# A change to a kernel

A Trainium2 kernel in Tile for eight cores. Each change is traced through the code before it is run; then its result is given, and at the end why.

## The inputs

From the reference program:

~~~python
kernel_name = 'mk_prb_d1_jaxref_r8_114a4e'
~~~

The reference program's inputs, by name, type and shape, before any split over the cores:

~~~text
L0_attn_x: bfloat16 [4, 512, 256]
L0_attn_wq: bfloat16 [256, 2048]
L0_attn_w_down: bfloat16 [256, 128]
L0_attn_w_up: bfloat16 [128, 4096]
L0_attn_wo: bfloat16 [2048, 256]
L0_ffn_gate_w: bfloat16 [8, 256]
L0_ffn_w1: bfloat16 [8, 256, 176]
L0_ffn_w2: bfloat16 [8, 176, 256]
L0_ffn_w3: bfloat16 [8, 256, 176]
L0_ffn_sw1: bfloat16 [256, 176]
L0_ffn_sw2: bfloat16 [176, 256]
L0_ffn_sw3: bfloat16 [256, 176]
~~~

## The kernel

This version passes the check below.

~~~python
import numpy as np
import ml_dtypes
import concourse.bass as bass
import concourse.tile as tile
from concourse import mybir
from concourse.masks import make_identity
from concourse.kernels.custom_comms.operand import get_peer_info
from concourse.libnrt import ArmIdentity
BF = mybir.dt.bfloat16
F32 = mybir.dt.float32
U32 = mybir.dt.uint32
ACTF = mybir.ActivationFunctionType
ALU = mybir.AluOpType
ET = mybir.EngineType
def input_shard_spec():
    return {
        "L0_attn_x": (("core_a", "core_b"), None, None),
        "L0_attn_wq": (None, "hbm"),
        "L0_attn_w_up": (None, "hbm"),
        "L0_attn_wo": ("hbm", None),
        "L0_ffn_w1": ("hbm", None, None),
        "L0_ffn_w3": ("hbm", None, None),
        "L0_ffn_w2": ("hbm", None, None),
        "L0_ffn_sw1": (None, "hbm"),
        "L0_ffn_sw3": (None, "hbm"),
        "L0_ffn_sw2": ("hbm", None),
    }
def rope_tables():
    inv = 1.0 / 10000.0 ** (np.arange(0, 128, 2, dtype=np.float32) / np.float32(128))
    ang = np.arange(512, dtype=np.float32)[:, None] * inv[None, :].astype(np.float32)
    cos = np.cos(ang).T
    sin = np.sin(ang).T
    cos = np.concatenate([cos, cos], 0).astype(ml_dtypes.bfloat16)
    sin = np.concatenate([sin, sin], 0).astype(ml_dtypes.bfloat16)
    return np.ascontiguousarray(np.stack([cos, sin, -sin], 1))
def kernel(tc, ins, outs):
    nc = tc.nc
    x = ins["L0_attn_x"]
    out = outs[0]
    pid = nc.vector.partition_id()
    cs_dram = nc.inline_tensor(rope_tables(), name="rope_cs")
    from contextlib import ExitStack
    with ExitStack() as st:
        cpool = st.enter_context(tc.sbuf_pool(name="const", bufs=1))
        wpool = st.enter_context(tc.sbuf_pool(name="weights", bufs=1))
        apool = st.enter_context(tc.sbuf_pool(name="acts", bufs=1))
        rpool = st.enter_context(tc.sbuf_pool(name="rope", bufs=2))
        ppool = st.enter_context(tc.sbuf_pool(name="probs", bufs=2))
        opool = st.enter_context(tc.sbuf_pool(name="onorm", bufs=3))
        psp = st.enter_context(tc.psum_pool(name="ps", bufs=8))
        def smt():
            return psp.tile([128, 512], F32, name="bank")
        x_sb = apool.tile([128, 4, 256], BF, name="x_sb")
        xv = x.rearrange("b (i p) d -> p (b i) d", p=128)
        nc.sync.dma_start(x_sb[:, 0:2, :], xv[:, 0:2, :])
        nc.scalar.dma_start(x_sb[:, 2:4, :], xv[:, 2:4, :])
        wd = wpool.tile([128, 2, 128], BF, name="wd")
        nc.sync.dma_start(wd[:], ins["L0_attn_w_down"].rearrange("(p k) c -> p k c", k=2))
        gw_sb = wpool.tile([8, 256], BF, name="gw_sb")
        nc.sync.dma_start(gw_sb[:], ins["L0_ffn_gate_w"][:, :])
        wup = wpool.tile([128, 8, 2, 128], BF, name="wup")
        nc.sync.dma_start(wup[:].rearrange("p h s c -> p (h s c)"), ins["L0_attn_w_up"][:, :])
        wq = wpool.tile([128, 2, 1024], BF, name="wq")
        nc.sync.dma_start(wq[:], ins["L0_attn_wq"].rearrange("(p k) c -> p k c", k=2))
        cs = wpool.tile([128, 3, 512], BF, name="cs")
        nc.sync.dma_start(cs[:], cs_dram[:, :, :])
        w1 = wpool.tile([128, 4, 2, 176], BF, name="w1")
        w3 = wpool.tile([128, 4, 2, 176], BF, name="w3")
        sw1 = wpool.tile([128, 2, 88], BF, name="sw1")
        sw3 = wpool.tile([128, 2, 88], BF, name="sw3")
        nc.sync.dma_start(w1[:], ins["L0_ffn_w1"].rearrange("e (p k) h -> p e k h", k=2))
        nc.sync.dma_start(w3[:], ins["L0_ffn_w3"].rearrange("e (p k) h -> p e k h", k=2))
        nc.sync.dma_start(sw1[:], ins["L0_ffn_sw1"].rearrange("(p k) h -> p k h", k=2))
        nc.sync.dma_start(sw3[:], ins["L0_ffn_sw3"].rearrange("(p k) h -> p k h", k=2))
        wo = wpool.tile([128, 8, 256], BF, name="wo")
        nc.sync.dma_start(wo[:], ins["L0_attn_wo"].rearrange("(h p) d -> p h d", p=128))
        w2 = wpool.tile([128, 7, 256], BF, name="w2")
        w2f = ins["L0_ffn_w2"].rearrange("e h d -> (e h) d")
        sw2 = ins["L0_ffn_sw2"]
        nc.gpsimd.memset(w2[:, 6, :], 0.0)
        nc.sync.dma_start(w2[:, 0:5, :], w2f[0:640, :].rearrange("(j p) d -> p j d", p=128))
        nc.sync.dma_start(w2[0:64, 5, :], w2f[640:704, :])
        nc.sync.dma_start(w2[64:128, 5, :], sw2[0:64, :])
        nc.sync.dma_start(w2[0:24, 6, :], sw2[64:88, :])
        scr = cpool.tile([128, 2], F32, name="scr")
        nc.vector.memset(scr[:], 1.0)
        nc.scalar.activation(scr[:, 0:1], scr[:, 1:2], ACTF.Sqrt)
        ident = cpool.tile([128, 128], BF, name="ident")
        make_identity(nc, ident[:])
        warm = cpool.tile([128, 512], BF, name="warm")
        nc.gpsimd.memset(warm[:], 0.0)
        wps = smt()
        def warmup(n):
            for _ in range(n):
                nc.tensor.matmul(wps[:], lhsT=warm[:, 0:128], rhs=warm[:], start=True, stop=True)
        warmup(3)
        ones = cpool.tile([128, 128], BF, name="ones")
        nc.vector.memset(ones[:], 1.0)
        iota8 = cpool.tile([128, 8], F32, name="iota8")
        nc.gpsimd.iota(iota8[:], pattern=[[1, 8]], base=0, channel_multiplier=0, allow_small_or_imprecise_dtypes=True)
        iown = cpool.tile([128, 4], F32, name="iown")
        nc.vector.tensor_copy(iown[:], iota8[:, bass.ds((pid % 2) * 4, 4)])
        ckv1 = apool.tile([128, 4, 129], BF, name="ckv1")
        nc.vector.memset(ckv1[:, :, 128:129], 1.0)
        def tr_x(src, dst, eng):
            v = src[:].rearrange("p i (d k) -> p i k d", k=2)
            for h in range(2):
                ps = smt()
                pb = ps[:].bitcast(BF)[:, 0:512].rearrange("p (k t) -> p k t", k=2)
                for i in range(2):
                    for k in range(2):
                        nc.tensor.transpose(pb[:, k, i * 128 : (i + 1) * 128], v[:, 2 * h + i, k, :], ident[:])
                eng[h](dst[:, :, h * 256 : h * 256 + 256], pb)
        xT = apool.tile([128, 2, 512], BF, name="xT")
        tr_x(x_sb, xT, [nc.scalar.copy, nc.scalar.copy])
        warmup(4)
        stats = apool.tile([128, 4, 6], F32, name="stats")
        mv = apool.tile([128, 4, 2], F32, name="mv")
        for i in range(4):
            nc.vector.bn_stats(stats[:, i, :], x_sb[:, i, :])
            nc.vector.bn_aggr(mv[:, i, :], stats[:, i, :])
        vare = apool.tile([128, 4], F32, name="vare")
        nc.vector.tensor_scalar(vare[:], mv[:, :, 1], 1e-5, None, ALU.add)
        sd = apool.tile([128, 4], F32, name="sd")
        nc.scalar.activation(sd[:], vare[:], ACTF.Sqrt)
        rstd = apool.tile([128, 4], F32, name="rstd")
        nc.vector.reciprocal(rstd[:], sd[:])
        xn = apool.tile([128, 4, 256], BF, name="xn")
        for i in range(4):
            nc.vector.tensor_scalar(xn[:, i, :], x_sb[:, i, :], mv[:, i, 0:1], rstd[:, i : i + 1], ALU.subtract, ALU.mult)
        scr2 = cpool.tile([128, 1], F32, name="scr2")
        nc.scalar.activation(scr2[:], sd[:, 0:1], ACTF.Exp, scale=-1.0)
        xnT = apool.tile([128, 2, 512], BF, name="xnT")
        tr_x(xn, xnT, [nc.vector.tensor_copy, nc.vector.tensor_copy])
        gwT = apool.tile([128, 2, 8], BF, name="gwT")
        gps = smt()
        gpb = gps[:].bitcast(BF)[:, 0:16].rearrange("p (k e) -> p k e", k=2)
        gv = gw_sb[:].rearrange("e (d k) -> e k d", k=2)
        for k in range(2):
            nc.tensor.transpose(gpb[:, k, :], gv[:, k, :], ident[0:8, 0:8])
        nc.vector.tensor_copy(gwT[:], gpb)
        lps = smt()
        for k in range(2):
            nc.tensor.matmul(lps[:, 32:40], lhsT=ones[:], rhs=gwT[:, k, :], start=(k == 0), stop=(k == 1))
        for i in range(4):
            for k in range(2):
                nc.tensor.matmul(
                    lps[:, i * 8 : i * 8 + 8], lhsT=xT[:, k, i * 128 : (i + 1) * 128], rhs=gwT[:, k, :], start=(k == 0), stop=(k == 1)
                )
        mG = apool.tile([128, 4, 8], F32, name="mG")
        nc.vector.tensor_tensor(
            mG[:], lps[:, 32:40].unsqueeze(1).to_broadcast([128, 4, 8]), mv[:, :, 0:1].to_broadcast([128, 4, 8]), ALU.mult
        )
        lg = apool.tile([128, 4, 8], F32, name="lg")
        nc.vector.tensor_tensor(lg[:], lps[:, 0:32].rearrange("p (i e) -> p i e", e=8), mG[:], ALU.subtract)
        lg2 = apool.tile([128, 4, 8], F32, name="lg2")
        nc.vector.tensor_tensor(lg2[:], lg[:], rstd[:].unsqueeze(2).to_broadcast([128, 4, 8]), ALU.mult)
        eg = apool.tile([128, 4, 8], F32, name="eg")
        nc.scalar.activation(eg[:], lg2[:], ACTF.Exp, scale=-1.0)
        nc.vector.tensor_scalar(eg[:], eg[:], 1.0, None, ALU.add)
        sg = apool.tile([128, 4, 8], F32, name="sg")
        nc.vector.reciprocal(sg[:], eg[:])
        mx = apool.tile([128, 4, 8], F32, name="mx")
        mi = apool.tile([128, 4, 8], U32, name="mi")
        for i in range(4):
            nc.vector.max(mx[:, i, :], sg[:, i, :])
            nc.vector.max_index(mi[:, i, :], mx[:, i, :], sg[:, i, :])
        mif = apool.tile([128, 4, 2], F32, name="mif")
        nc.vector.tensor_copy(mif[:], mi[:, :, 0:2])
        den = apool.tile([128, 4], F32, name="den")
        nc.vector.scalar_tensor_tensor(den[:], mx[:, :, 0], 1e-20, mx[:, :, 1], ALU.add, ALU.add)
        rden = apool.tile([128, 4], F32, name="rden")
        nc.vector.reciprocal(rden[:], den[:])
        wts = apool.tile([128, 4, 2], F32, name="wts")
        nc.vector.scalar_tensor_tensor(
            wts[:], mx[:, :, 0:2], 1.25, rden[:].unsqueeze(2).to_broadcast([128, 4, 2]), ALU.mult, ALU.mult
        )
        eq = apool.tile([128, 4, 2, 4], F32, name="eq")
        nc.vector.tensor_tensor(
            eq[:], iown[:].unsqueeze(1).unsqueeze(1).to_broadcast([128, 4, 2, 4]), mif[:].unsqueeze(3).to_broadcast([128, 4, 2, 4]), ALU.is_equal
        )
        nc.vector.tensor_tensor(eq[:], eq[:], wts[:].unsqueeze(3).to_broadcast([128, 4, 2, 4]), ALU.mult)
        cown = apool.tile([128, 4, 4], F32, name="cown")
        nc.vector.tensor_tensor(cown[:], eq[:, :, 0, :], eq[:, :, 1, :], ALU.add)
        ckvT = apool.tile([128, 512], BF, name="ckvT")
        ps = smt()
        for k in range(2):
            nc.tensor.matmul(ps[:], lhsT=wd[:, k, :], rhs=xnT[:, k, :], start=(k == 0), stop=(k == 1))
        nc.scalar.copy(ckvT[:], ps[:])
        wk = wpool.tile([128, 4, 2, 2, 64], BF, name="wk")
        for s in range(2):
            nc.gpsimd.tensor_copy(wk[:, :, s], wup[:, :, 0, :].rearrange("p (g a) (c s) -> p g s a c", g=4, s=2)[:, :, s])
        wqv = wq[:].rearrange("p k (g c s) -> p k g s c", g=4, s=2)
        cos_b = cs[:, 0:1, :].to_broadcast([128, 2, 512])
        sin_b = cs[:, 1:3, :]
        rot_all = apool.tile([128, 4, 2, 2, 512], BF, name="rot_all")
        kr_all = rot_all[:, :, 0]
        qr_all = rot_all[:, :, 1]
        def rope(g, w, mm):
            raw = rpool.tile([128, 2, 512], BF, name="raw", bufs=4)
            for h in range(2):
                ps = smt()
                mm(ps, h)
                nc.scalar.copy(raw[:, h, :], ps[:])
            A = rpool.tile([128, 2, 512], BF, name="A", bufs=3)
            B = rpool.tile([128, 2, 512], BF, name="B", bufs=3)
            nc.vector.tensor_tensor(A[:], raw[:], cos_b, ALU.mult)
            (nc.vector if g == 0 else nc.gpsimd).tensor_tensor(B[:], raw[:], sin_b, ALU.mult)
            nc.vector.tensor_tensor(rot_all[:, g, w], A[:], B[:, ::-1, :], ALU.add)
        def proj(g):
            def mmq(ps, h):
                for k in range(2):
                    nc.tensor.matmul(ps[:], lhsT=wqv[:, k, g, h, :], rhs=xnT[:, k, :], start=(k == 0), stop=(k == 1))
            def mmk(ps, h):
                nc.tensor.matmul(ps[:], lhsT=wk[:, g, h].rearrange("p a c -> p (a c)"), rhs=ckvT[:], start=True, stop=True)
            rope(g, 1, mmq)
            rope(g, 0, mmk)
        proj(0)
        ps = smt()
        cb = ps[:].bitcast(BF)[:, 0:512].rearrange("p (i c) -> p i c", c=128)
        for i in range(4):
            nc.tensor.transpose(cb[:, i, :], ckvT[:, i * 128 : (i + 1) * 128], ident[:])
        nc.scalar.copy(ckv1[:, :, 0:128], cb)
        gt = apool.tile([128, 4, 896], BF, name="gt")
        nc.gpsimd.memset(gt[:, :, 792:896], 0.0)
        def moe_up(i, c):
            segs = (0, 1) if c == 0 else (2, 3)
            ts = slice(i * 128, (i + 1) * 128)
            hu = []
            for wt, swt in ((w1, sw1), (w3, sw3)):
                ps = smt()
                hu.append(ps)
                for k in range(2):
                    nc.tensor.matmul(
                        ps[:, 0:352].rearrange("p (e h) -> p e h", e=2),
                        lhsT=xnT[:, k, ts],
                        rhs=wt[:, segs[0] : segs[0] + 2, k, :],
                        start=(k == 0),
                        stop=(k == 1),
                    )
                if c == 1:
                    for k in range(2):
                        nc.tensor.matmul(ps[:, 352:440], lhsT=xnT[:, k, ts], rhs=swt[:, k, :], start=(k == 0), stop=(k == 1))
            hps, ups = hu
            width = 352 if c == 0 else 440
            th = opool.tile([128, 440], F32, name="th", bufs=2)
            nc.scalar.activation(th[:, 0:width], hps[:, 0:width], ACTF.Tanh, scale=0.5)
            sl = opool.tile([128, 440], BF, name="sl")
            nc.vector.scalar_tensor_tensor(sl[:, 0:width], th[:, 0:width], 1.0, hps[:, 0:width], ALU.add, ALU.mult)
            for n, e in enumerate(segs):
                nc.vector.scalar_tensor_tensor(
                    gt[:, i, e * 176 : e * 176 + 176],
                    ups[:, n * 176 : n * 176 + 176],
                    cown[:, i, e : e + 1],
                    sl[:, n * 176 : n * 176 + 176],
                    ALU.mult,
                    ALU.mult,
                )
            if c == 1:
                nc.vector.scalar_tensor_tensor(gt[:, i, 704:792], ups[:, 352:440], 0.5, sl[:, 352:440], ALU.mult, ALU.mult)
        gT = apool.tile([128, 7, 512], BF, name="gT")
        def gtr(m):
            w = 128
            ps = smt()
            pb = ps[:].bitcast(BF)[:, 0:512]
            for i in range(4):
                nc.tensor.transpose(pb[0:w, i * 128 : (i + 1) * 128], gt[:, i, m * 128 : m * 128 + w], ident[:])
            (nc.scalar.copy if m % 2 or m > 3 else nc.vector.tensor_copy)(gT[0:w, m, :], pb[0:w, :])
        wvT = wpool.tile([128, 8, 128], BF, name="wvT")
        wvo = wpool.tile([128, 8, 256], BF, name="wvo")
        def wvo_tr():
            ps = smt()
            pb = ps[:].bitcast(BF).rearrange("p (h l) -> p h l", h=8)
            for h in range(8):
                nc.tensor.transpose(pb[:, h, :], wup[:, h, 1, :], ident[:])
            nc.vector.tensor_copy(wvT[:], pb)
        def wvo_mm(g):
            ps = smt()
            pv = ps[:].rearrange("p (b d) -> p b d", d=256)
            for h in range(2):
                nc.tensor.matmul(pv[:, h, :], lhsT=wvT[:, g * 2 + h, :], rhs=wo[:, g * 2 + h, :], start=True, stop=True)
            nc.scalar.copy(wvo[:, g * 2 : g * 2 + 2, :], pv)
        oT = apool.tile([128, 8, 512], BF, name="oT")
        ri_all = apool.tile([128, 4, 4, 2], F32, name="ri_all")
        SCALE = 128.0 ** -0.5
        pts = [None] * 4
        POFF = [0, 512, 1024, 896]
        def scores(g):
            pt = ppool.tile([128, 2, 1280], BF, name="pt")
            pts[g] = pt
            for js in ((0,), (1, 3), (2,)):
                scs = [smt(), smt()]
                o0 = POFF[js[0]]
                n = 0
                for j in js:
                    w = 512 - 128 * j
                    for s in range(2):
                        for a in range(2):
                            pr = slice(a * 64, a * 64 + 64)
                            nc.tensor.matmul(
                                scs[a][:, n : n + w],
                                lhsT=kr_all[pr, g, s, j * 128 : (j + 1) * 128],
                                rhs=qr_all[pr, g, s, j * 128 : 512],
                                start=(s == 0),
                                stop=(s == 1),
                            )
                    n += w
                for a in range(2):
                    nc.scalar.activation(pt[:, a, o0 : o0 + n], scs[a][:, 0:n], ACTF.Exp, scale=SCALE)
                for j in js:
                    dg = pt[:, :, POFF[j] : POFF[j] + 128]
                    nc.gpsimd.affine_select(dg, dg, pattern=[[0, 2], [1, 128]], compare_op=ALU.is_ge, fill=0.0, base=0, channel_multiplier=-1)
        def attv(g, i):
            pt = pts[g]
            av = smt()
            for a in range(2):
                for j in range(i + 1):
                    c0 = POFF[j] + (i - j) * 128
                    nc.tensor.matmul(
                        av[:, a * 129 : a * 129 + 129],
                        lhsT=pt[:, a, c0 : c0 + 128],
                        rhs=ckv1[:, j, :],
                        start=(j == 0),
                        stop=(j == i),
                    )
            avv = av[:, 0:258].rearrange("p (a c) -> p a c", c=129)
            ri = ri_all[:, g, i, :]
            nc.vector.reciprocal(ri, avv[:, :, 128])
            on = opool.tile([128, 2, 128], BF, name="on")
            nc.vector.tensor_tensor(on[:], avv[:, :, 0:128], ri.unsqueeze(2).to_broadcast([128, 2, 128]), ALU.mult)
            ab = av[:].bitcast(BF)[:, 768:1024].rearrange("p (a t) -> p a t", a=2)
            for a in range(2):
                nc.tensor.transpose(ab[:, a, :], on[:, a, :], ident[:])
            nc.scalar.copy(oT[:, 2 * g : 2 * g + 2, i * 128 : (i + 1) * 128], ab)
        base = apool.tile([128, 4, 256], F32, name="base")
        part = apool.tile([128, 4, 256], BF, name="part")
        pos = [None] * 4
        def out_a(i):
            po = smt()
            pos[i] = po
            ts = slice(i * 128, (i + 1) * 128)
            for m in range(7):
                w = 128
                nc.tensor.matmul(po[:, 0:256], lhsT=gT[0:w, m, ts], rhs=w2[0:w, m, :], start=(m == 0), stop=(m == 6))
        def out_base(i):
            nc.vector.scalar_tensor_tensor(base[:, i, :], x_sb[:, i, :], 0.5, pos[i][:, 0:256], ALU.mult, ALU.add)
        def out_b(i):
            po = smt()
            ts = slice(i * 128, (i + 1) * 128)
            for h in range(8):
                nc.tensor.matmul(po[:, 0:256], lhsT=oT[:, h, ts], rhs=wvo[:, h, :], start=(h == 0), stop=(h == 7))
            nc.vector.tensor_tensor(part[:, i, :], base[:, i, :], po[:, 0:256], ALU.add)
        def safe_attention():
            with tc.For_i(0, 4) as g:
                with tc.For_i(0, 4) as i:
                    ql = opool.tile([128, 2, 128], BF, name="ql")
                    nc.vector.tensor_copy(ql[:], qr_all[:, bass.ds(g, 1), :, bass.ds(i * 128, 128)].rearrange("p o s t -> p (o s) t"))
                    kl = opool.tile([128, 2, 512], BF, name="kl")
                    nc.vector.tensor_copy(kl[:], kr_all[:, bass.ds(g, 1), :, :].rearrange("p o s t -> p (o s) t"))
                    sc = smt()
                    av = smt()
                    for a in range(2):
                        pr = slice(a * 64, a * 64 + 64)
                        for s in range(2):
                            nc.tensor.matmul(
                                sc[:],
                                lhsT=ql[pr, s, :],
                                rhs=kl[pr, s, :],
                                start=(s == 0),
                                stop=(s == 1),
                            )
                        sf = rpool.tile([128, 512], F32, name="sf")
                        nc.vector.tensor_tensor(sf[:], sc[:], negm[:, bass.ds(384 - i * 128, 512)], ALU.add)
                        nm = opool.tile([128, 1], F32, name="nm")
                        nc.vector.reduce_max(nm[:], sf[:], axis=mybir.AxisListType.X)
                        nc.vector.tensor_scalar(nm[:], nm[:], -SCALE, None, ALU.mult)
                        pf = opool.tile([128, 512], BF, name="pf")
                        nc.scalar.activation(pf[:], sf[:], ACTF.Exp, bias=nm[:], scale=SCALE)
                        tb = sc[:].bitcast(BF)
                        for j in range(4):
                            nc.tensor.transpose(tb[:, j * 128 : (j + 1) * 128], pf[:, j * 128 : (j + 1) * 128], ident[:])
                        pT = opool.tile([128, 512], BF, name="pT")
                        nc.vector.tensor_copy(pT[:], tb[:, 0:512])
                        for j in range(4):
                            nc.tensor.matmul(
                                av[:, 0:129], lhsT=pT[:, j * 128 : (j + 1) * 128], rhs=ckv1[:, j, :], start=(j == 0), stop=(j == 3)
                            )
                        rs = opool.tile([128, 1], F32, name="rs")
                        nc.vector.reciprocal(rs[:], av[:, 128:129])
                        o1 = opool.tile([128, 128], BF, name="o1")
                        nc.vector.tensor_scalar(o1[:], av[:, 0:128], rs[:], None, ALU.mult)
                        ob = av[:].bitcast(BF)[:, 768:896]
                        nc.tensor.transpose(ob, o1[:], ident[:])
                        nc.vector.tensor_copy(oT[:, bass.ds(g * 2 + a, 1), bass.ds(i * 128, 128)].rearrange("p o t -> p (o t)"), ob)
        moe_up(0, 0)
        moe_up(0, 1)
        proj(1)
        scores(0)
        moe_up(1, 0)
        moe_up(1, 1)
        proj(2)
        wvo_tr()
        scores(1)
        for i in range(4):
            attv(0, i)
        moe_up(2, 0)
        moe_up(2, 1)
        proj(3)
        wvo_mm(0)
        wvo_mm(1)
        wvo_mm(2)
        wvo_mm(3)
        scores(2)
        for i in range(4):
            attv(1, i)
        moe_up(3, 0)
        moe_up(3, 1)
        scores(3)
        negm = cpool.tile([128, 896], F32, name="negm")
        nc.gpsimd.memset(negm[:], 0.0)
        nc.gpsimd.affine_select(negm[:], negm[:], pattern=[[-1, 896]], compare_op=ALU.is_ge, fill=-1e37, base=384, channel_multiplier=1)
        gtr(0)
        attv(2, 0)
        gtr(1)
        attv(2, 1)
        gtr(2)
        attv(2, 2)
        gtr(3)
        attv(2, 3)
        for i in range(4):
            attv(3, i)
        gtr(4)
        gtr(5)
        gtr(6)
        rif = ri_all[:].rearrange("p a b c -> p (a b c)")
        rcl = apool.tile([128, 32], F32, name="rcl")
        nc.vector.tensor_scalar(rcl[:], rif, 1e-25, 1e25, ALU.max, ALU.min)
        bad = apool.tile([128, 32], BF, name="bad")
        nc.vector.tensor_tensor(bad[:], rcl[:], rif, ALU.not_equal)
        bps = smt()
        nc.tensor.matmul(bps[0:1, 0:32], lhsT=ones[:, 0:1], rhs=bad[:], start=True, stop=True)
        flag = apool.tile([1, 1], mybir.dt.int32, name="flag")
        nc.vector.reduce_max(flag[:], bps[0:1, 0:32], axis=mybir.AxisListType.X)
        for i in range(4):
            out_a(i)
        with tc.manual_schedule(engines={ET.DVE}):
            unsafe = nc.values_load(flag[0:1, 0:1], min_val=0, max_val=128)
            with tc.If(unsafe > 0):
                safe_attention()
            for i in range(4):
                out_base(i)
            for i in range(4):
                out_b(i)
        recv = apool.tile([128, 8, 1024], BF, name="recv")
        fin = apool.tile([128, 4, 4, 256], BF, name="fin")
        outv = out.rearrange("b (i p) d -> p i b d", p=128)
        with tc.collective(replica_groups=[list(range(8))], shared_outs=[recv[:]], sems=4) as cc:
            sems = cc.sems
            by_logical = {ArmIdentity(k, n=128).logical: ArmIdentity(k, n=128) for k in range(128)}
            for arm in tc.SwitchCoreId([ET.Pool, ET.DVE, ET.SP], n=128):
                r = arm.logical % 8
                home = arm.logical - r
                if r == 0:
                    total = 0
                    for q in range(1, 8):
                        total += get_peer_info(by_logical[home + q].pa, arm.pa).peer_dma_mask.bit_count()
                    cc.wait_entry_barrier(synchronizes=[recv[:]])
                    rv = recv[:].rearrange("p (b s) c -> p s b c", s=2)
                    for i in range(4):
                        cs_ = slice(i * 256, i * 256 + 256)
                        cc.wait_inc(sems[i], total, acquire=[recv[:, :, cs_]])
                        nc.vector.tensor_tensor(fin[:, i, 0, :], part[:, i, :], recv[:, 1, cs_], ALU.add)
                        nc.vector.tensor_tensor(fin[:, i, 1, :], recv[:, 2, cs_], recv[:, 3, cs_], ALU.add)
                        nc.sync.dma_start(outv[:, i, 0:2], fin[:, i, 0:2])
                        nc.vector.tensor_tensor(fin[:, i, 2:4, :], rv[:, 0, 2:4, cs_], rv[:, 1, 2:4, cs_], ALU.add)
                        nc.sync.dma_start(outv[:, i, 2:4], fin[:, i, 2:4])
                else:
                    to = get_peer_info(arm.pa, by_logical[home].pa)
                    for i in range(4):
                        cc.remote_dma(
                            recv[:, r, i * 256 : i * 256 + 256],
                            part[:, i, :],
                            remote_sem=sems[i],
                            pid=to.peer_pid,
                            routing_id=to.peer_routing_id,
                            dma_engine_mask=to.peer_dma_mask,
                        )
~~~

## The check

Each version is built for the chip and then run in the instruction-level simulator with its race detector on. The run must end, and the outputs must be finite and agree with the reference within bounds. A version can fail by a data race, a semaphore race, a deadlock, NaN or inf, wrong values, a read of memory that it has not written, or a refusal by the build. The simulator fills memory that was never written with NaN and refuses most reads of bytes that still belong to an earlier tile. Tile gives a tile its slot at its first write; tiles of one tag take their slots in the order in which the code first writes them, while other ready work may be reordered; a deadlock over slots is found when the kernel is built. The race detector takes semaphore waits and drains, with what follows from them, as order. Queue order serves between TensorE's matmuls and transposes, except in the row-tile case below; on another engine it does not order a compute instruction's write after an earlier compute instruction's read, whatever the distance. It also counts as data races, when nothing orders them, two engines on one PSUM bank and 32-partition quadrant, reads included; two matmuls from different row tiles of one tiling mode into one bank and quadrant; and two Pool instructions in which different Q7 cores both read or both write the same 16 partitions, the cores being counted from each operand's start partition. A wait on an engine's compute instruction covers its earlier compute instructions. Most reads of SBUF or PSUM bytes last written under another tensor's name are refused, padding included.

## Change 1, to the kernel above

~~~diff
--- before.py
+++ after.py
@@ -47,9 +47,12 @@
         rpool = st.enter_context(tc.sbuf_pool(name="rope", bufs=2))
         ppool = st.enter_context(tc.sbuf_pool(name="probs", bufs=2))
         opool = st.enter_context(tc.sbuf_pool(name="onorm", bufs=3))
-        psp = st.enter_context(tc.psum_pool(name="ps", bufs=8))
+        psp = st.enter_context(tc.psum_pool(name="ps", bufs=4))
+        psm = st.enter_context(tc.psum_pool(name="psm", bufs=4))
         def smt():
             return psp.tile([128, 512], F32, name="bank")
+        def fill():
+            return psm.tile([128, 512], F32, name="fbank")
         x_sb = apool.tile([128, 4, 256], BF, name="x_sb")
         xv = x.rearrange("b (i p) d -> p (b i) d", p=128)
         nc.sync.dma_start(x_sb[:, 0:2, :], xv[:, 0:2, :])
@@ -228,7 +231,7 @@
             ts = slice(i * 128, (i + 1) * 128)
             hu = []
             for wt, swt in ((w1, sw1), (w3, sw3)):
-                ps = smt()
+                ps = fill()
                 hu.append(ps)
                 for k in range(2):
                     nc.tensor.matmul(
@@ -261,7 +264,7 @@
         gT = apool.tile([128, 7, 512], BF, name="gT")
         def gtr(m):
             w = 128
-            ps = smt()
+            ps = fill()
             pb = ps[:].bitcast(BF)[:, 0:512]
             for i in range(4):
                 nc.tensor.transpose(pb[0:w, i * 128 : (i + 1) * 128], gt[:, i, m * 128 : m * 128 + w], ident[:])
@@ -269,13 +272,13 @@
         wvT = wpool.tile([128, 8, 128], BF, name="wvT")
         wvo = wpool.tile([128, 8, 256], BF, name="wvo")
         def wvo_tr():
-            ps = smt()
+            ps = fill()
             pb = ps[:].bitcast(BF).rearrange("p (h l) -> p h l", h=8)
             for h in range(8):
                 nc.tensor.transpose(pb[:, h, :], wup[:, h, 1, :], ident[:])
             nc.vector.tensor_copy(wvT[:], pb)
         def wvo_mm(g):
-            ps = smt()
+            ps = fill()
             pv = ps[:].rearrange("p (b d) -> p b d", d=256)
             for h in range(2):
                 nc.tensor.matmul(pv[:, h, :], lhsT=wvT[:, g * 2 + h, :], rhs=wo[:, g * 2 + h, :], start=True, stop=True)
~~~

### Trace

**Step 1. The hunks.**
- Hunk 1: pool `ps` drops from `bufs=8` to `bufs=4`. A new pool `psm` has `bufs=4`. `smt()` keeps tag `bank`, and the new `fill()` hands out `[128, 512]` F32 tiles under tag `fbank`.
- Hunk 2: in `moe_up`, the two tiles `hps` and `ups` come from `fbank`.
- Hunk 3: in `gtr`, the transpose tile comes from `fbank`.
- Hunk 4: in `wvo_tr` and `wvo_mm`, each tile comes from `fbank`.
- Unchanged users of `bank`: `wps`, `tr_x`, `gps`, `lps`, the `ckvT` tile, `rope`, the `cb` tile, `scores`, `attv`, `bps`, `out_a`, `out_b`, and `sc` and `av` in `safe_attention`.

**Step 2. Does PSUM still fit?** One tile is 512 × 4 = 2048 bytes, one bank. Four `bank` slots and four `fbank` slots make 8 banks, or 16 KiB per partition. The Trainium skill's PSUM page gives exactly 8 banks of 2 KiB. The space is full but not exceeded.

**Step 3. Are the new operands legal?** Shape, dtype and space of the `fill()` tiles equal those of `smt()`. In `moe_up` the matmuls write columns 0:352 and, for `c == 1`, 352:440, and the reads cover `0:width` with width 352 or 440. In `gtr` the bitcast region 0:512 is written by four transposes of 128 and then copied whole. `wvo_tr` fills 8 × 128 bf16 columns, the whole bank, and reads all of it. `wvo_mm` writes 2 × 256 fp32 columns and reads both. No byte is read that the same tile did not write. `psm` is entered in the same `ExitStack` as the others, so its lifetime covers every use.

**Step 4. `fbank` by hand.** `moe_up(0, 0)` takes slots 0 and 1, and `moe_up(0, 1)` takes 2 and 3. `moe_up(1, 0)` needs slot 0, whose readers are the Tanh and the `sl` operation of the first call; slot 1 is read by the two `gt` operations. None of these waits for a later `fbank` tile. `wvo_tr` takes one tile, freed by a vector copy, and each `wvo_mm` takes one, freed by `nc.scalar.copy`. The seven `gtr` tiles are each freed by one copy into `gT`. At most two tiles are needed at once, so four slots suffice here.

**Step 5. `bank` early on, with four slots.** `wps` is first written in `warmup(3)` and last written in `warmup(4)`, after `tr_x(x_sb, ...)`. During that span `tr_x` takes two tiles, each freed by a scalar copy. Three slots cover it. Next come two tiles for `xnT`, then `gps`, freed by the `gwT` copy, then `lps`, freed by the `mG` and `lg` operations. `lps` is read only by operations that depend on `mv` and `gwT`, not on any later tile. This part completes.

**Step 6. `bank` in the middle.** `rope` takes two tiles in turn, each freed by its scalar copy into `raw`. `scores(g)` takes `scs = [smt(), smt()]` three times; each pair is freed by its two Exp activations. For `js = (1, 3)` the columns are 384 and then 128, 512 in total, which is still one bank per tile. `attv` holds one tile through matmuls, `reciprocal`, `on`, two transposes and the copy into `oT`. Its chain never asks for another `bank` tile. At most two are required at once, so no cycle arises.

**Step 7. `bank` at the end: who holds what?** `bps` takes a slot and is freed by `nc.vector.reduce_max(flag[:], ...)`. Then the code runs:

`for i in range(4): out_a(i)`

Each call does `po = smt()` and `pos[i] = po`. By hand: i=0 puts `pos[0]` in a slot, i=1 `pos[1]`, i=2 `pos[2]`, i=3 `pos[3]`, the last after `bps` or an earlier `attv` tile lets go. The seven matmuls write each tile, and nothing in `out_a` reads it. The only reader is

`nc.vector.scalar_tensor_tensor(base[:, i, :], x_sb[:, i, :], 0.5, pos[i][:, 0:256], ...)`

inside `out_base`. So until `out_base` runs, all four slots of `bank` are occupied. Under eight slots four would remain free; now zero remain.

**Step 8. Does anything request a `bank` tile before `out_base`?** The order under `tc.manual_schedule(engines={ET.DVE})` is `values_load`, then `with tc.If(unsafe > 0): safe_attention()`, then `out_base(0..3)`, then `out_b(0..3)`. Inside `safe_attention` the loop body has `sc = smt()` and `av = smt()`. `sc` is first written by the matmul on `ql` and `kl`, and needs a slot. A `bank` slot comes free only when some `pos[i]` is released, which needs `out_base(i)`.

**Step 9. Can `out_base` move ahead of the If?** It is a vector instruction, and the manual schedule keeps the vector engine's instructions in written order. The If body contains vector work of its own, such as `tensor_copy(ql[:], ...)` and `reduce_max(nm[:], ...)`, all written before `out_base`. An If is also scheduled as one unit, with outside instructions not interleaved into it. So `out_base(0)` comes after the whole body.

**Step 10. Can `sc` get its slot before `pos[3]`?** Tiles of one tag are first written in code order, and `out_a(0..3)` precede the If. `sc` is the fifth live tile after them, so postponing `out_a` does not help. The branch being untaken at run time does not help either: slots are assigned when the kernel is built, with the body present. The cycle is: `sc` waits for a `pos` slot, `pos` waits for `out_base`, and `out_base` waits behind the If that contains `sc`.

**Step 11. Could `sc` use `fbank`?** `safe_attention` still calls `smt()`, which returns `psp.tile(..., name="bank")`. The four `fbank` slots, idle after `gtr(6)`, belong to another pool and are not lent.

**Step 12. Remaining place: `out_b`.** Its `po` tiles come after `out_base` in the code and would find slots as `pos` tiles are released. No separate fault arises there.

**Step 13. Weighing.** Space, operand legality, the `fbank` rotation and the earlier `bank` uses all close. One fault remains, and it does not depend on timing: four held `pos` tiles fill the halved pool while the fallback body in the If asks for two more. The forecast is a deadlock over slots, reported while the kernel is built.

Verdict before the run: it deadlocks (chance of passing: 3 in 100).

### Result

The version deadlocked.

~~~text
concourse.bass_interp.DeadlockException: Deadlock detected!
Tile bank_1000 (needed by I-971, BassTileConditionalBlock from kernel.py::451) is waiting for a slot of tag 'bank' (without tag= or offset=, a tile's tag is its name) of pool 'ps' (bufs=4); all of that tag's slots are held by bank_923, bank_931, bank_939, bank_947.
If the tiles on a line above must be live at the same time, raise bufs= for their tag or give some of them another tag.
Core 0, ins I-1052, InstTensorScalarPtr from kernel.py::349 deadlocked waiting for instruction I-971, BassTileConditionalBlock from kernel.py::451 to start in instruction I-1052
Core 0, ins I-1053, InstTensorScalarPtr from kernel.py::349 deadlocked waiting for instruction I-1052, InstTensorScalarPtr from kernel.py::349 to start in instruction I-1053
Core 0, ins I-1054, InstTensorScalarPtr from kernel.py::349 deadlocked waiting for instruction I-1053, InstTensorScalarPtr from kernel.py::349 to start in instruction I-1054
Core 0, ins I-1057, InstMatmult from kernel.py::354 deadlocked waiting for instruction I-1026, InstTensorCopy from kernel.py::397 to complete in instruction I-1057
Core 0, ins I-1057, InstMatmult from kernel.py::354 deadlocked waiting for instruction I-1017, InstMatmult from kernel.py::388 to start in instruction I-1057
Core 0, ins I-1058, InstMatmult from kernel.py::354 deadlocked waiting for instruction I-1026, InstTensorCopy from kernel.py::397 to complete in instruction I-1058
Core 0, ins I-1058, InstMatmult from kernel.py::354 deadlocked waiting for instruction I-1017, InstMatmult from kernel.py::388 to start in instruction I-1058
Core 0, ins I-1058, InstMatmult from kernels/tile_own_4886828fad0
~~~

## Trying a fix

Steps 7 to 10 found this fault: bank_923, bank_931, bank_939 and bank_947 are the four `pos` tiles, and bank_1000, needed by block I-971, is `sc`. The repair must give `sc` and `av` two slots not held across the If; `fbank` has four, idle by then.

~~~diff
--- before.py
+++ after.py
@@ -361,6 +361,6 @@
                     kl = opool.tile([128, 2, 512], BF, name="kl")
                     nc.vector.tensor_copy(kl[:], kr_all[:, bass.ds(g, 1), :, :].rearrange("p o s t -> p (o s) t"))
-                    sc = smt()
-                    av = smt()
+                    sc = fill()
+                    av = fill()
                     for a in range(2):
                         pr = slice(a * 64, a * 64 + 64)
~~~

The If body now asks `ps` for nothing. Its two tiles need two of four `fbank` slots, and every earlier `fbank` tile is released by readers written before the If. After the block, `out_base` frees the `pos` slots for `out_b`. PSUM stays at 8 banks, and shape and dtype are unchanged. The cut message might hide another shortage, but steps 4 to 6 leave none, so that risk is small. Chance of passing: 93 in 100.

The patched version passed the check.

The run confirms that the deadlock is gone once `sc` and `av` come from `fbank`; it does not test either call alone, nor was the patched version run on a chip. The patch removes the shortage where it arises, in the body of the If. It gives up a little of the split: attention tiles of the fallback now share the fill pool. Pool sizes of 6 and 2 would be another place to mend, untested.

## Why change 1 failed

The rule that decides the case is stated by the message: tiles of one tag share its `bufs` slots, and tiles that must be live together need that many. Four `pos` tiles live across the If, plus `sc` and `av` in its body, make six. Before the change, `bufs=8` covered the six; hunk 1 left four.

On a chip. The build stops while the instructions are being ordered, so no program exists and nothing reaches a chip.

The trace in hindsight. Steps 7 to 10 decided it. The message confirms them with four named holders and I-1052 waiting for I-971. Step 10's claim that an untaken branch still needs its slots is settled too: the conditional block itself is what waits. The counts in steps 2, 4 and 6 agree with the code on recount: eight banks, two `fbank` tiles at once, and 384 plus 128 columns. Steps 4, 5, 6 and 12, which found no other deadlock, get support from the patched version, which keeps both pools at four slots. Step 11 named the idle `fbank` slots that the patched version uses.

To carry over. When a pool is split or shrunk, add the tiles that must stay live across an If, here because the manual schedule keeps their readers behind it, to all the tiles of the same tag in its body, even if the branch is rarely taken, and compare the sum with `bufs`.
